# A change to a kernel

A Trainium2 kernel in raw Bass. Each change is traced through the code before it is run; then its result is given, and at the end why.

## The inputs

The reference program's inputs, by name, type and shape:

~~~text
x: float32 [2, 512, 128]
cond_256: float32 [2, 32]
L0_cond_rms_w: float32 [128]
L0_cond_wg_W: float32 [128, 8]
L0_cond_wg_b: float32 [8]
L0_cond_gg_W: float32 [32, 8]
L0_cond_gg_b: float32 [8]
L0_cond_W1: float32 [8, 128, 256]
L0_cond_b1: float32 [8, 256]
L0_cond_W2: float32 [8, 256, 256]
L0_cond_b2: float32 [8, 256]
L0_cond_W3: float32 [8, 256, 128]
L0_cond_b3: float32 [8, 128]
L0_ffn_q_w: float32 [128, 128]
L0_ffn_q_b: float32 [128]
L0_ffn_k_w: float32 [128, 64]
L0_ffn_k_b: float32 [64]
L0_ffn_v_w: float32 [128, 64]
L0_ffn_v_b: float32 [64]
L0_ffn_o_w: float32 [128, 128]
L0_ffn_o_b: float32 [128]
L0_ffn_router_w: float32 [128, 8]
L0_ffn_router_b: float32 [8]
L0_ffn_w1: float32 [8, 128, 256]
L0_ffn_b1: float32 [8, 256]
L0_ffn_w2: float32 [8, 256, 128]
L0_ffn_b2: float32 [8, 128]
L1_cond_Wqkv: float32 [384, 128]
L1_cond_bqkv: float32 [384]
L1_cond_Wout: float32 [128, 128]
L1_cond_bout: float32 [128]
L1_cond_Wc1: float32 [128, 160]
L1_cond_bc1: float32 [128]
L1_cond_Wc2: float32 [16, 128]
L1_cond_bc2: float32 [16]
L1_cond_We1: float32 [128, 32]
L1_cond_be1: float32 [128]
L1_cond_We2: float32 [128, 128]
L1_cond_be2: float32 [128]
L1_cond_ln_g: float32 [128]
L1_cond_ln_b: float32 [128]
L1_ffn_router_w: float32 [16, 128]
L1_ffn_router_b: float32 [16]
L1_ffn_w1: float32 [16, 128, 512]
L1_ffn_b1: float32 [16, 512]
L1_ffn_w2: float32 [16, 512, 128]
L1_ffn_b2: float32 [16, 128]
~~~

## The kernel

This version passes the check below. Parts that the changes do not touch are left out, as marked.

~~~python
import concourse.bass as bass
from concourse import mybir
from contextlib import ExitStack
P = 128
B, S, D = 2, 512, 128
TPB = S // P
NT = B * TPB
EA, MA = 8, 256
EB, MB = 8, 256
EC, MC = 16, 512
CAP = 160
NSLOT = EC * CAP
NST = NSLOT // P
H = 16
HPG = 4
NG = H // HPG
SL = 32
VW = 16
HD = (4, 8)
# ... lines 20 to 31 left out
def places(fields):
    at, out = 0, {}
# ... lines 34 to 39 left out
def build(nc, x_tok_d, xT_d, early_d, late_d, sel_d, wa_d, wb_d, wc_d, out_d):
# ... lines 41 to 43 left out
    with ctx:
# ... lines 45 to 75 left out
        c0 = sb("c0", [P, NT, D])
        y = c0
        work = sb("work", [P, 4608])
        moe = work[:, 0:NT * D].rearrange("p (t d) -> p t d", d=D)
# ... lines 80 to 82 left out
        OT, aoT, tT = work[:, 3072:3584], work[:, 3584:4096], work[:, 4096:4608]
# ... lines 84 to 87 left out
        NV = B * TPB * H * VW
        v_c = sb("v_c", [P, NV + S])
        vaug = v_c[:, 0:NV].rearrange("p (b t h v) -> p b t h v", b=B, t=TPB, h=H)
        cT = v_c[:, NV:NV + S]
# ... lines 92 to 102 left out
        fz = sb("fz", [B, D])
# ... lines 104 to 109 left out
        coh = sb("coh", [P, TPB, H])
        coh2 = sb("coh2", [P, B, TPB, H])
        vsum = sb("vsum", [P, B, P])
# ... lines 113 to 122 left out
        pk_tok = wb[:, :, :].rearrange("p e n -> p (e n)")[:, 0:NST * D].rearrange("p (t d) -> p t d", d=D)
# ... lines 124 to 126 left out
        eo_tok = wb[:, :, :].rearrange("p e n -> p (e n)")[:, 0:NST * D].rearrange("p (t d) -> p t d", d=D)
        got = xT_yT[:, :, :].rearrange("p k (t d) -> p k t d", d=D)
        PS = ctx.enter_context(nc.psum_tensor("PS", [P, 8, 512], F32))
        SLOTS = {"m0": (0, 1), "m1": (1, 2), "s0": (2, 4), "s1": (4, 6), "pv": (6, 7), "mi": (7, 8)}
        full = {s: sem("full_" + s) for s in SLOTS}
        taken = {s: sem("taken_" + s) for s in SLOTS}
# ... lines 133 to 168 left out
        def la(name):
            a, b = LATE_AT[name]
            return late[:, a:b]
        ident = ea("ident")
        filled_at = {}
        def wait_full(eng, key):
            s, n = filled_at[key]
            eng.wait_ge(full[s], n)
            return ps(s)
        def wait_taken(eng, key):
            s, n = filled_at[key]
            eng.wait_ge(taken[s], n)
# ... lines 181 to 227 stand in the diff
                    pe.wait_ge(taken[s], fills[s])
                fills[s] += 1
                filled_at[key] = (s, fills[s])
                return ps(s)
            def filled(last, key):
                last.then_inc(full[filled_at[key][0]], 1)
            def transposes(key, s, tiles, n=P, k=P):
                p = claim(key, s)
# ... lines 236 to 238 left out
                filled(last, key)
            def field(step):
                if step == 0:
                    pe.wait_ge(late_in, 16)
                    p = claim("field0", "mi")
                    mm(p[:, 0:B], la("we1"), ea("cond"), start=True, stop=True)
                    filled(mm(p[:, B:2 * B], la("wc1c"), ea("cond"), start=True, stop=True), "field0")
                elif step == 1:
                    pe.wait_ge(field_rT, 1)
                    p = claim("field1", "mi")
                    filled(mm(p[0:B, 0:P], rT[:, :], la("we2"), start=True, stop=True), "field1")
                elif step == 2:
                    pe.wait_ge(field_fp, 1)
                    p = claim("field2", "mi")
                    filled(nc.tensor.transpose(p[:, 0:B], fz[:, :], ident[0:B, 0:B]), "field2")
                elif step == 3:
                    wait_taken(pe, "field2")
                    p = claim("field3", "mi")
                    filled(mm(p[0:B, :], fpT[:, :], la("pe"), start=True, stop=True), "field3")
                elif step == 4:
                    wait_taken(pe, "field3")
                    p = claim("field4", "mi")
                    for st in range(TPB):
                        last = nc.tensor.transpose(p[:, st * B:(st + 1) * B], fe[:, st * P:(st + 1) * P], ident[0:B, 0:B])
                    filled(last, "field4")
            def attention(L):
                hd = HD[L]
                src = c0 if L == 0 else x1
                def cT_(b):
# ... lines 268 to 271 left out
                    transposes((L, "cT", b), "mi", [src[:, b * TPB + t, :] for t in range(TPB)])
                def qk(b, i):
                    wait_taken(pe, (L, "cT", b))
                    w = la("wqk0") if L == 0 else la(("wq1", "wk1")[i])
                    filled(mm(claim((L, "qk", b, i), "mi"), w, cT, start=True, stop=True), (L, "qk", b, i))
                def v(b):
                    wait_taken(pe, (L, "cT", b))
                    p = claim((L, "v", b), "mi")
                    for t in range(TPB):
                        last = mm(p[:, t * P:t * P + H * hd], cT[:, t * P:(t + 1) * P], la("wv0" if L == 0 else "wv1"),
                                  start=True, stop=True)
                    filled(last, (L, "v", b))
                def tanh(b):
                    filled(mm(claim(("tanh", b), "mi"), la("wc1x"), cT, start=True, stop=True), ("tanh", b))
                def coh_(b):
                    wait_taken(pe, ("tanh", b))
                    p = claim(("coh", b), "mi")
                    for t in range(TPB):
                        last = mm(p[:, t * H:(t + 1) * H], tT[:, t * P:(t + 1) * P], la("wc2"), start=True, stop=True)
                    filled(last, ("coh", b))
                def vsum_(b):
                    wait_taken(pe, (L, "v", b))
                    p = claim(("vsum", b), "mi")
                    for t in range(TPB):
                        last = mm(p[:, 0:P], la("ones"), vaug[:, b, t, :, 0:hd], start=(t == 0), stop=(t == TPB - 1))
                    filled(last, ("vsum", b))
                def stack(G, i):
                    b, g = divmod(G, NG)
                    if G == 0:
                        pe.wait_ge(sel_in, 16 * (L + 1))
                    wait_taken(pe, (L, "qk", b, L))
                    hi, lo = ((kH, kL), (qH, qL))[i] if L else (qH, qL)
                    w = (2, 0)[i]
                    key = (L, "stack", G, i)
# ... lines 306 to 319 stand in the diff
                    pe.wait_ge(MP_ready, L * NGB + G + 1)
                    p = claim((L, "mT", G), "mi")
                    for qt in range(TPB):
                        last = mm(p[:, qt * P:(qt + 1) * P], MP[:, qt, :, :].rearrange("p j s -> p (j s)"), ident_r[:, :],
                                  start=True, stop=True)
                    filled(last, (L, "mT", G))
                def scores(i, jp):
                    G, kt = divmod(i, TPB)
                    if kt == 0 and jp == 0:
                        wait_taken(pe, (L, "mT", G))
                    p = claim((L, "s", i, jp), f"s{jp}")
                    for j in range(2):
                        last = mm(p[:, j, :], Kp[:, G % 3, 2 * jp + j, kt * P:(kt + 1) * P], Qm[:, G % 2, :],
                                  start=True, stop=True)
                    filled(last, (L, "s", i, jp))
                def values(i):
                    G, kt = divmod(i, TPB)
                    b, g = divmod(G, NG)
                    if kt == 0:
                        claim((L, "pv", G), "pv")
                        wait_taken(pe, (L, "v", b))
                    p = ps("pv")
                    for jp in range(2):
                        wait_taken(pe, (L, "s", i, jp))
                    for j in range(HPG):
                        r = 2 * (i % 2) + j // 2
                        last = mm(p[SL * j:SL * j + VW, :], vaug[:, b, kt, g * HPG + j, :], E4[:, r, j % 2, :],
                                  start=(kt == 0), stop=(kt == TPB - 1), tile_position=(0, SL * j))
                    if kt < TPB - 1:
                        last.then_inc(pv_read, 1)
                    else:
                        filled(last, (L, "pv", G))
                def turn(G):
                    wait_taken(pe, (L, "pv", G))
                    transposes((L, "o", G), "mi", [OT[:, q * P:(q + 1) * P] for q in range(TPB)])
                def aoT_(b):
                    if L == 0:
                        wait_taken(pe, (L, "o", (b + 1) * NG - 1))
                    else:
                        pe.wait_ge(ao_ready, b + 1)
                    transposes((L, "aoT", b), "mi", [ao[:, q, :] for q in range(TPB)])
                def proj(b):
                    wait_taken(pe, (L, "aoT", b))
                    if L == 0:
# ... lines 364 to 373 stand in the diff
                    n, src, w = (EB, mlaT, "rb_w") if L == 0 else (EC, yT, "rc_w")
                    for t in range(TPB):
                        T = b * TPB + t
                        last = mm(p[:, t * n:(t + 1) * n], src[:, T * P:(T + 1) * P], la(w), start=True, stop=True)
                    filled(last, (L, "logits", b))
                    if L == 1:
                        pe.wait_ge(ohb_ready, b + 1)
                        pe.wait_ge(consts_b, 2)
                        p = claim(("count", b), "mi")
                        for t in range(TPB):
                            T = b * TPB + t
                            for u in range(T + 1):
                                last = mm(p[:, t * EC:(t + 1) * EC], before_b[:, :] if u == T else ones_b[:, :],
                                          ohb[:, u, :], start=(u == 0), stop=(u == T))
                        filled(last, ("count", b))
                def job(name, *at):
                    if name == "stackK":
                        stack(at[0], 0)
# ... lines 392 to 401 stand in the diff
                    job("maxT", 0)
                    maxima(TPB, 1)
# ... lines 404 to 420 stand in the diff
                a0 = EARLY_AT["cond_rep"][0] + b * P
                last = mm(p[:, b * EA:(b + 1) * EA], early[:, a0:a0 + P], ea("gg"), start=True, stop=True)
            filled(last, "gb")
            pe.wait_ge(xT_in, 16)
            def a_h1(n):
# ... lines 426 to 428 left out
                p = claim(("a1", n), "s0")
                for c in range(2):
                    last = mm(p[:, c, :], wa[:, e, c * P:(c + 1) * P], xT[:, b * S:(b + 1) * S], start=True, stop=True)
                filled(last, ("a1", n))
            def a_h2(n):
                e = n % EA
                wait_taken(pe, ("a1", n))
                p = claim(("a2", n), "s1")
                for c in range(2):
                    for k in range(2):
                        o = MA + k * MA + c * P
                        last = mm(p[:, c, :], wa[:, e, o:o + P], h1[:, k, :], start=(k == 0), stop=(k == 1))
                filled(last, ("a2", n))
            def a_out(n):
                e = n % EA
                wait_taken(pe, ("a2", n))
                p = claim(("a3", n), "m1" if n % 2 else "m0")
                for t in range(TPB):
                    for k in range(2):
                        o = 3 * MA + k * P
                        last = mm(p[:, t * P:(t + 1) * P], h2[:, k, t * P:(t + 1) * P], wa[:, e, o:o + P],
                                  start=(k == 0), stop=(k == 1))
                filled(last, ("a3", n))
            def weights(kind, b, rows):
                pe.wait_ge(cw_ready, (b + 1) if kind == "a" else B + b + 1)
                transposes((kind, "cwT", b), "mi", [cw[:, b * TPB + t, :] for t in range(TPB)], n=EA)
                wait_taken(pe, (kind, "cwT", b))
                p = claim((kind, "bias", b), "pv" if kind == "a" else "mi")
                for t in range(TPB):
                    last = mm(p[:, t * P:(t + 1) * P], cwT[:, t * P:(t + 1) * P], rows[0:EA, :], start=True, stop=True)
                filled(last, (kind, "bias", b))
            a_h1(0)
            pe.wait_ge(gate_w_ready, 1)
            p = claim("gl", "m0")
            for t in range(NT):
                last = mm(p[:, t * EA:(t + 1) * EA], xT[:, t * P:(t + 1) * P], wgs[:, :], start=True, stop=True)
            filled(last, "gl")
# ... lines 466 to 472 stand in the diff
                a_h1(n)
                a_out(n - 1)
# ... lines 475 to 481 stand in the diff
            first["main"]()
            pe.wait_ge(wb_in, 16)
            def b_h1(n):
                b, e = divmod(n, EB)
                p = claim(("b1", n), f"s{n % 2}")
                for c in range(2):
                    last = mm(p[:, c, :], wb[:, e, c * P:(c + 1) * P], mlaT[:, b * S:(b + 1) * S], start=True, stop=True)
                filled(last, ("b1", n))
            def b_out(n):
# ... lines 491 to 493 left out
                p = claim(("b2", n), "m1" if n % 2 else "m0")
                for t in range(TPB):
                    for k in range(2):
                        o = MB + k * P
                        last = mm(p[:, t * P:(t + 1) * P], hb[:, k, t * P:(t + 1) * P], wb[:, e, o:o + P],
# ... lines 499 to 516 stand in the diff
            CT = ("m0", "m1", "pv", "mi")
            for q in range(NST // 4):
                transposes(("pk", q), CT[q % 4], [pk_tok[:, 4 * q + i, :] for i in range(4)])
            for q in range(NST // 4):
                wait_taken(pe, ("pk", q))
            def c_h1(e):
                if e % 4 == 0:
                    pe.wait_ge(wc_in[e // 4], 16)
                p = claim(("c1", e), f"s{e % 2}")
                for c in range(FC):
                    last = mm(p[:, c // 2, (c % 2) * CAP:(c % 2 + 1) * CAP], wc[e][:, c * P:(c + 1) * P],
                              pkT[:, e * CAP:(e + 1) * CAP], start=True, stop=True)
                filled(last, ("c1", e))
            def c_out(e):
                wait_taken(pe, ("c1", e))
                p = claim(("c2", e), "m1" if e % 2 else "m0")
                for c in range(FC):
                    o = MC + c * P
                    last = mm(p[:, 0:CAP], wc[e][:, o:o + P], hC[:, e % 2, c, :], start=(c == 0), stop=(c == FC - 1))
                filled(last, ("c2", e))
# ... lines 537 to 546 left out
        def _(act):
            A = nc.scalar.activation
            def field(step):
                if step == 0:
                    p = wait_full(act, "field0")
                    A(rT[:, :], p[:, 0:B], ACT.Relu, bias=la("be1")).then_inc(field_rT, 1)
                    A(bc1c[:, :], p[:, B:2 * B], ACT.Identity, bias=la("bc1")).then_inc(taken["mi"], 1)
                elif step == 1:
                    act.wait_ge(field_var, 1)
                    A(fsd[:, 1:2], fsd[:, 0:1], ACT.Sqrt).then_inc(field_sd, 1)
                elif step == 3:
# ... lines 558 to 561 left out
            for t in range(NT):
                last = A(moe[:, t, :], x_tok[:, t, :], ACT.Square, accum_out=ssq[:, t:t + 1])
# ... lines 564 to 575 left out
            def attention(L):
                def cT_(b):
                    p = wait_full(act, (L, "cT", b))
                    A(cT, p, ACT.Copy).then_inc(taken["mi"], 1)
                def qk(b, i):
                    p = wait_full(act, (L, "qk", b, i))
                    hi = kH if i else qH
                    A(hi[:, :], p, ACT.Identity, bias=la("bqk0" if L == 0 else ("bq1", "bk1")[i])).then_inc(H_done, 1)
                def tanh(b):
                    p = wait_full(act, ("tanh", b))
                    A(tT, p, ACT.Tanh, bias=bc1c[:, b:b + 1]).then_inc(taken["mi"], 1)
                def coh_(b):
                    wait_taken(act, ("coh", b))
                    A(coh[:, :, :], coh2[:, b, :, :], ACT.Exp, scale=-1.0).then_inc(coh_e, 1)
                def stackK(G, half):
                    p = wait_full(act, (L, "stack", G, 0))
                    for j in (2 * half, 2 * half + 1):
                        r = slice(SL * j, SL * (j + 1))
                        last = A(Kp[r, G % 3, j, :], p[r, :], ACT.Identity, bias=la("minus")[r, :])
                    if half:
                        last.then_inc(taken["mi"], 1)
                def stackQ(G):
                    p = wait_full(act, (L, "stack", G, 1))
                    A(Qs[:, G % 3, :], p, ACT.Copy).then_inc(taken["mi"], 1)
                def exps(i, jp):
                    G, kt = divmod(i, TPB)
                    if jp == 0 and kt != 1 and i:
                        Gu, ku = divmod(i - 2, TPB)
                        act.wait_ge(pv_read, (L * NGB + Gu) * (TPB - 1) + ku + 1)
                    p = wait_full(act, (L, "s", i, jp))
                    A(E4[:, 2 * (i % 2) + jp, :, :], p, ACT.Exp, scale=float(HD[L]) ** -0.5).then_inc(taken[f"s{jp}"], 1)
                def take_values(G):
                    p = wait_full(act, (L, "pv", G))
                    A(OT, p, ACT.Copy).then_inc(taken["pv"], 1)
                def aoT_(b):
                    p = wait_full(act, (L, "aoT", b))
                    A(aoT, p, ACT.Copy).then_inc(taken["mi"], 1)
                def proj(b):
                    if L == 0:
                        p = wait_full(act, ("mla", b))
                        A(mlaT[:, b * S:(b + 1) * S], p, ACT.Identity, bias=la("bo0")).then_inc(taken["mi"], 1)
                    else:
                        p = wait_full(act, ("yT", b))
                        A(yT[:, b * S:(b + 1) * S], p, ACT.Identity, bias=la("bout_col")).then_inc(taken["mi"], 1)
                def logits(b):
# ... lines 621 to 628 left out
                def job(name, *at):
                    if name in ("stackK", "stackK2"):
                        stackK(at[0], int(name == "stackK2"))
                    elif name in ("cT", "qk", "tanh", "coh", "stackQ", "aoT", "proj", "logits"):
                        {"logits": logits, "cT": cT_, "qk": qk, "tanh": tanh, "coh": coh_, "stackQ": stackQ, "aoT": aoT_,
                         "proj": proj}[name](*at)
                def main():
# ... lines 636 to 656 stand in the diff
                p = wait_full(act, ("b1", n))
                e = n % EB
                if n >= 2:
                    wait_full(act, ("b2", n - 2))
                hb = h1 if n % 2 == 0 else h2
                for c in range(2):
# ... lines 663 to 677 stand in the diff
                p = wait_full(act, ("pk", q))
                A(pkT[:, q * 512:(q + 1) * 512], p, ACT.Copy).then_inc(taken[filled_at[("pk", q)][0]], 1)
            for e in range(EC):
                p = wait_full(act, ("c1", e))
                if e >= 2:
                    wait_full(act, ("c2", e - 2))
# ... lines 684 to 693 left out
        def _(dve):
# ... lines 695 to 700 left out
            def wide(ap, n):
                return ap.unsqueeze(2).to_broadcast([ap.shape[0], ap.shape[1], n])
            def top2(E, p_or_l, tiles):
# ... lines 704 to 711 left out
                io = ea("iota")[:, 0:E].unsqueeze(1).to_broadcast([P, len(tiles), E])
# ... lines 713 to 727 left out
            V.tensor_scalar(ssq[:, :], ssq[:, :], 1.0 / D, 1e-6, ALU.mult, ALU.add).then_inc(var_done, 1)
            p = wait_full(dve, "gb")
            pv = p[:, 0:B * EA].rearrange("p (b e) -> p b e", b=B)
            V.tensor_tensor(gbias[:, :, :], pv, ea("gg_b").unsqueeze(1).to_broadcast([P, B, EA]), ALU.add).then_inc(taken["mi"], 1)
            dve.wait_ge(taken["mi"], 1)
            link(V.tensor_tensor(gbias[:, :, :], gbias[:, :, :], ea("wg_b").unsqueeze(1).to_broadcast([P, B, EA]), ALU.add))
# ... lines 734 to 736 left out
            pv = p[:, 0:NT * EA].rearrange("p (t e) -> p t e", e=EA)
            V.tensor_tensor(lg[:, :, 0:EA], pv, wide(rstd[:, :], EA), ALU.mult).then_inc(taken["m0"], 1)
            dve.wait_ge(taken["m0"], 1)
            for b in range(B):
                last = V.tensor_tensor(lg[:, b * TPB:(b + 1) * TPB, 0:EA], lg[:, b * TPB:(b + 1) * TPB, 0:EA],
                                       gbias[:, b, :].unsqueeze(1).to_broadcast([P, TPB, EA]), ALU.add)
# ... lines 743 to 745 left out
            link(V.tensor_tensor(cw[:, :, :], oh[:, 0, :, 0:EA], oh[:, 1, :, 0:EA], ALU.add))
            V.tensor_tensor(cw[:, :, :], cw[:, :, :], pr[:, :, 0:EA], ALU.mult).then_inc(cw_ready, B)
            def h2_out(n):
                p = wait_full(dve, ("a2", n))
                e = n % EA
                for c in range(2):
                    o = EARLY_AT["b2a"][0] + 2 * e + c
                    last = V.tensor_scalar(h2[:, c, :], p[:, c, :], early[:, o:o + 1], 0.0, ALU.add, ALU.max)
                last.then_inc(taken["s1"], 1)
            acc_at = {}
            def combine(kind, n, acc):
# ... lines 757 to 761 left out
                for t in range(TPB):
                    T = b * TPB + t
                    last = V.scalar_tensor_tensor(acc[:, T, :], p[:, t * P:(t + 1) * P], cw[:, T, e:e + 1], acc[:, T, :],
                                                  ALU.mult, ALU.add)
# ... lines 766 to 768 left out
            def weights(kind, b, acc):
                p = wait_full(dve, (kind, "cwT", b))
                V.tensor_copy(cwT[:, :], p[0:EA, :]).then_inc(taken["mi"], 1)
                p = wait_full(dve, (kind, "bias", b))
                V.tensor_copy(acc[:, b * TPB:(b + 1) * TPB, :].rearrange("p t d -> p (t d)"), p).then_inc(
                    taken[filled_at[(kind, "bias", b)][0]], 1)
                wait_taken(dve, (kind, "bias", b))
            def field(step):
                if step == 1:
                    p = wait_full(dve, "field1")
                    V.tensor_tensor(fz[:, :], p[0:B, 0:P], la("be2")[0:B, :], ALU.add).then_inc(taken["mi"], 1)
# ... lines 780 to 782 left out
                    V.tensor_scalar(fsd[:, 0:1], fag[:, 1:2], 1e-5, None, ALU.add).then_inc(field_var, 1)
                elif step == 2:
# ... lines 785 to 787 left out
                    link(V.tensor_tensor(fz[:, :], fz[:, :], la("ln_g")[0:B, :], ALU.mult))
                    V.tensor_tensor(fz[:, :], fz[:, :], la("ln_b")[0:B, :], ALU.add).then_inc(field_fp, 1)
                    p = wait_full(dve, "field2")
                    V.tensor_copy(fpT[:, :], p[:, 0:B]).then_inc(taken["mi"], 1)
                elif step == 3:
# ... lines 793 to 796 left out
                    V.tensor_scalar(fe[:, :], fe[:, :], fsd[:, 3:4], FI, ALU.mult, ALU.mult).then_inc(taken["mi"], 1)
                elif step == 4:
                    p = wait_full(dve, "field4")
                    V.tensor_copy(faT[:, :, :], p[:, 0:TPB * B].rearrange("p (t b) -> p t b", b=B)).then_inc(taken["mi"], 1)
            def attention(L):
                hd = HD[L]
                def qk(b, i):
                    p = wait_full(dve, (L, "qk", b, i))
                    dve.wait_ge(H_done, (b + 1) if L == 0 else B + 2 * b + i + 1)
                    hi, lo = (kH, kL) if i else (qH, qL)
                    bias = la("bqk0" if L == 0 else ("bq1", "bk1")[i])
                    V.scalar_tensor_tensor(lo[:, :], p, bias, hi[:, :], ALU.add, ALU.subtract).then_inc(taken["mi"], 1)
                def v(b):
# ... lines 810 to 813 left out
                    for t in range(TPB):
                        last = V.tensor_tensor(vaug[:, b, t, :, 0:hd], pvv[:, t, :].rearrange("p (h d) -> p h d", d=hd),
                                               la("bv0" if L == 0 else "bv1").rearrange("p (h d) -> p h d", d=hd), ALU.add)
                    last.then_inc(taken["mi"], 1)
                def coh_(b):
                    p = wait_full(dve, ("coh", b))
                    V.tensor_tensor(coh2[:, b, :, :], p[:, 0:TPB * H].rearrange("p (t h) -> p t h", h=H),
                                    la("bc2").unsqueeze(1).to_broadcast([P, TPB, H]), ALU.add).then_inc(taken["mi"], 1)
                def vsum_(b):
                    p = wait_full(dve, ("vsum", b))
                    V.tensor_copy(vsum[:, b, :], p[:, 0:P]).then_inc(taken["mi"], 1)
                    dve.wait_ge(coh_e, b + 1)
                    link(V.tensor_scalar(coh[:, :, :], coh[:, :, :], 1.0, None, ALU.add))
                    link(V.reciprocal(coh[:, :, :], coh[:, :, :]))
                    link(V.tensor_scalar(coh2[:, b, :, :], coh[:, :, :], 1e-8, None, ALU.add))
                    link(V.reciprocal(coh2[:, b, :, :], coh2[:, b, :, :]))
                    link(V.scalar_tensor_tensor(coh2[:, b, :, :], coh[:, :, :], 1.0 - FI, coh2[:, b, :, :], ALU.mult, ALU.mult))
                def maxima(m, half):
                    G, qt = divmod(m, TPB)
                    if G >= NGB:
                        return
                    for j in (2 * half, 2 * half + 1):
                        key = (L, "max", G, qt, j)
                        p = wait_full(dve, key)
                        V.reduce_max(mx[:, G % 2, qt, j:j + 1], p, AX.X).then_inc(taken[filled_at[key][0]], 1)
                def place(G):
# ... lines 840 to 845 left out
                def put_maxima(G):
                    p = wait_full(dve, (L, "mT", G))
                    V.tensor_tensor(Qm[:, G % 2, :], p, Qs[:, G % 3, :], ALU.add).then_inc(taken["mi"], 1)
                def norm(G):
                    b, g = divmod(G, NG)
                    p = wait_full(dve, (L, "o", G))
                    o = p.rearrange("p (t j s) -> p t j s", t=TPB, j=HPG)
                    link(V.reciprocal(rden[:, :, :], o[:, :, :, hd]))
                    if L == 1:
                        link(V.tensor_tensor(rden[:, :, :], rden[:, :, :], coh2[:, b, :, g * HPG:(g + 1) * HPG], ALU.mult))
                    if L == 0 and G == 0:
                        dve.wait_ge(zeroed, 16)
                    a = ao[:, :, :].rearrange("p t (h d) -> p t h d", d=hd)
                    for t in range(TPB):
                        last = V.tensor_tensor(a[:, t, g * HPG:(g + 1) * HPG, :], o[:, t, :, 0:hd], wide(rden[:, t, :], hd),
                                               ALU.mult)
                    last.then_inc(taken["mi"], 1)
                def aoT_(b):
                    if L == 1:
                        wait_taken(dve, (L, "o", (b + 1) * NG - 1))
                        for t in range(TPB):
# ... lines 867 to 877 stand in the diff
                    n, rb = ((EB, "rb_b"), (EC, "rc_b"))[L]
                    p = wait_full(dve, (L, "logits", b))
                    V.tensor_tensor(lg[:, T, 0:n], p[:, 0:TPB * n].rearrange("p (t e) -> p t e", e=n),
                                    la(rb).unsqueeze(1).to_broadcast([P, TPB, n]), ALU.add).then_inc(taken["mi"], 1)
                    wait_taken(dve, (L, "logits", b))
                    if L == 0:
                        softmax8(2 + b, tiles)
                        top2(EB, pr, tiles)
                        link(V.tensor_tensor(rsm[:, T], top8[:, T, 0], top8[:, T, 1], ALU.add))
                        link(V.tensor_scalar(rsm[:, T], rsm[:, T], 1e-8, None, ALU.add))
                        link(V.reciprocal(rsm[:, T], rsm[:, T]))
                        link(V.tensor_tensor(cw[:, T, :], oh[:, 0, T, 0:EB], oh[:, 1, T, 0:EB], ALU.add))
                        link(V.tensor_tensor(cw[:, T, :], cw[:, T, :], pr[:, T, 0:EB], ALU.mult))
                        V.tensor_tensor(cw[:, T, :], cw[:, T, :], wide(rsm[:, T], EB), ALU.mult).then_inc(cw_ready, 1)
                    else:
                        top2(EC, lg, tiles)
                        V.tensor_tensor(ohb[:, T, :], oh[:, 0, T, :], oh[:, 1, T, :], ALU.add).then_inc(ohb_ready, 1)
# ... lines 895 to 897 left out
                        V.tensor_tensor(pr[:, T, :], oh[:, 1, T, :], p, ALU.mult).then_inc(taken["mi"], 1)
# ... lines 899 to 901 left out
                        for k in range(2):
                            last = V.scalar_tensor_tensor(slot[:, k, T], idxf[:, T, k], float(CAP), pos[:, k, T],
                                                          ALU.mult, ALU.add)
                        link(last)
                        link(V.tensor_scalar(kept[:, :, T], pos[:, :, T], float(CAP), None, ALU.is_lt))
                        link(V.tensor_scalar(pos[:, :, T], kept[:, :, T], -2.0 * NSLOT, 2.0 * NSLOT, ALU.mult, ALU.add))
                        link(V.tensor_tensor(pos[:, :, T], pos[:, :, T], slot[:, :, T], ALU.add))
# ... lines 909 to 912 left out
                        link(V.tensor_scalar(gden[:, T], gate[:, 1, T], 1.0, None, ALU.add))
# ... lines 914 to 916 left out
                        link(V.tensor_tensor(gden[:, T], gate[:, 0, T], gate[:, 1, T], ALU.add))
                        link(V.tensor_scalar(gden[:, T], gden[:, T], 1e-9, None, ALU.add))
                        link(V.reciprocal(gden[:, T], gden[:, T]))
                        for k in range(2):
                            last = V.tensor_tensor(gate[:, k, T], gate[:, k, T], gden[:, T], ALU.mult)
                        link(last)
                def job(name, *at):
# ... lines 924 to 932 stand in the diff
                    put_maxima(0)
# ... lines 934 to 950 stand in the diff
            for n in range(1, NAB):
                combine("a", n - 1, c0)
# ... lines 953 to 978 stand in the diff
            for q in range(0, NST // 4, 2):
                p = wait_full(dve, ("pk", q))
                V.tensor_copy(pkT[:, q * 512:(q + 1) * 512], p).then_inc(taken[filled_at[("pk", q)][0]], 1)
            for e in range(EC):
                p = wait_full(dve, ("c2", e))
                o = LATE_AT["b2c"][0] + e
                V.tensor_scalar(eoT[:, e * CAP:(e + 1) * CAP], p[:, 0:CAP], late[:, o:o + 1], None, ALU.add).then_inc(
# ... lines 986 to 990 left out
            for t in range(NT):
                dve.wait_ge(got_in[t], 16 * 2)
                link(V.scalar_tensor_tensor(x1[:, t, :], got[:, 0, t, :], gate[:, 0, t:t + 1], x1[:, t, :], ALU.mult, ALU.add))
                last = V.scalar_tensor_tensor(x1[:, t, :], got[:, 1, t, :], gate[:, 1, t:t + 1], x1[:, t, :], ALU.mult, ALU.add)
# ... lines 995 to 997 left out
        def _(sp):
# ... lines 999 to 1005 left out
            sp.dma_start(packed_d.rearrange("(p r) d -> p (r d)", p=P).rearrange("p (a n) -> p a n", n=512),
                         ao[:, :, :].rearrange("p t d -> p (t d)").unsqueeze(1).to_broadcast([P, NSLOT // P * D // 512, 512])).then_inc(zeroed, 16)
            sp.dma_start(wb[:, :, :], wb_d).then_inc(wb_in, 16)
            wait_taken(sp, ("a3", NAB - 1))
            for q in (0, 1):
                sp.dma_start(wa[:, 4 * q:4 * q + 4, :], wc_d[:, 4 * q:4 * q + 4, :]).then_inc(wc_in[q], 16)
            wait_taken(sp, (1, "pv", B * NG - 1))
# ... lines 1013 to 1024 left out
        def _(pool):
# ... lines 1026 to 1029 left out
            nc.gpsimd.memset(vaug[:, :, :, :, :], 0.0).then_inc(pool_clear, 1)
            pool.wait_ge(pool_clear, 1)
            nc.gpsimd.memset(vaug[:, :, :, :, HD[0]:HD[0] + 1], 1.0).then_inc(clear0, 1)
            wait_full(pool, (0, "stack", B * NG - 1, 1))
# ... lines 1034 to 1049 left out
def kernel(**inputs):
# ... lines 1051 to 1064 left out
    x = a["x"].reshape(B * S, D)
    cond = a["cond_256"]
    q_w = a["L0_ffn_q_w"].reshape(D, H, D // H)[:, :, :HD[0]].reshape(D, H * HD[0])
    q_b = a["L0_ffn_q_b"].reshape(H, D // H)[:, :HD[0]].reshape(-1)
    wqkv, bqkv = a["L1_cond_Wqkv"], a["L1_cond_bqkv"]
    wc1 = a["L1_cond_Wc1"]
    s_, e_ = np.arange(S, dtype=f4), np.arange(0, D, 2, dtype=f4)
    inv = f4(10000.0) ** np.repeat(e_ / f4(D), 2)
# ... lines 1073 to 1100 left out
    for L in range(2):
# ... lines 1102 to 1131 left out
~~~

## The check

Each version is built for the chip and then run in the instruction-level simulator with its race detector on. The run must end, and the outputs must be finite and agree with the reference within bounds. A version can fail by a data race, a semaphore race, a deadlock, NaN or inf, wrong values, a read of memory that it has not written, or a refusal by the build. The simulator fills memory that was never written with NaN and refuses most reads of bytes that still belong to an earlier tile.

## Change 1, to the kernel above

~~~diff
--- before.py
+++ after.py
@@ -181,47 +181,34 @@
         NAB = B * EA
         NGB = B * NG
         STEPS = NGB * TPB
-        def jobs(L, i):
+        AHEAD = TPB + 2
+        def jobs(L, i, place):
             G, kt = divmod(i, TPB)
-            out = []
-            if kt == 0 and G + 2 < NGB:
-                out += [("stackK", G + 2)]
-            if kt == 1 and G + 2 < NGB:
-                out += [("stackK2", G + 2)]
-            if kt == 2:
-                out += [("turn", G - 1)] * (G > 0) + [("stackQ", G + 2)] * (G + 2 < NGB)
-            if kt == 3 and G + 1 < NGB:
-                out += [("maxT", G + 1)]
-            extra = {2: [("cT", 1)], 3: [("v", 1)], 6: [("qk", 1, 0)]}, \
-                {1: [("cT", 1)], 2: [("v", 1)], 3: [("tanh", 1)], 5: [("coh", 1)],
-                 6: [("vsum", 1), ("qk", 1, 0)], 7: [("qk", 1, 1)]}
-            out += extra[L].get(i, [])
-            if i == NG * TPB + 3:
-                out += [("aoT", 0)]
-            if i == NG * TPB + 6:
-                out += [("proj", 0)]
-            if i == STEPS - TPB:
-                out += [("logits", 0)]
-            if i == STEPS - 1 and L == 0:
-                out += [("weights", 0)]
+            more = G + 2 < NGB
+            if place == 0:
+                return {0: [("stackK", G + 2)] * more, 1: [("stackK2", G + 2)] * more, 2: [("turn", G - 1)] * (G > 0),
+                        3: [("maxT", G + 1)] * (G + 1 < NGB)}[kt]
+            out = [("stackQ", G + 2)] * (kt == 1 and more)
+            out += ({2: [("cT", 1)], 3: [("v", 1)], 6: [("qk", 1, 0)]},
+                    {0: [("cT", 1)], 2: [("v", 1)], 3: [("tanh", 1)], 4: [("coh", 1)], 6: [("qk", 1, 0)],
+                     7: [("qk", 1, 1)], 8: [("vsum", 1)]})[L].get(i, [])
+            out += {NG * TPB + 3: [("aoT", 0)], NG * TPB + 4: [("proj", 0)], NG * TPB + 6: [("y", 0)] * L,
+                    STEPS - TPB: [("logits", 0)], STEPS - 1: [("weights", 0)] * (L == 0)}.get(i, [])
             return out
-        def early_jobs(L):
-            out = [[] for _ in range(NAB)]
-            if L == 0:
-                out[9:] = [[("cT", 0)], [("qk", 0, 0)], [("v", 0), ("stackK", 0), ("stackK2", 0)],
-                           [("stackQ", 0), ("stackK", 1), ("stackK2", 1)], [("stackQ", 1), ("max", 0)],
-                           [("max", 1), ("max", 2)], [("max", 3)]]
-            else:
-                out[8:] = [[("cT", 0)], [("qk", 0, 0)], [("qk", 0, 1), ("v", 0)],
-                           [("tanh", 0), ("stackK", 0), ("stackK2", 0)],
-                           [("coh", 0), ("stackQ", 0)], [("vsum", 0), ("stackK", 1), ("stackK2", 1)],
-                           [("stackQ", 1), ("max", 0)], [("max", 1), ("max", 2)]]
-                out[15] += [("max", 3)]
-            return out
+        early_jobs = [{9: [("cT", 0)], 10: [("qk", 0, 0)], 11: [("v", 0), ("stackK", 0), ("stackK2", 0)],
+                       12: [("stackQ", 0), ("max", 0)], 13: [("stackK", 1), ("stackK2", 1), ("max", 1)],
+                       14: [("stackQ", 1), ("max", 2)], 15: [("max", 3)]},
+                      {8: [("cT", 0)], 9: [("qk", 0, 0)], 10: [("qk", 0, 1), ("v", 0)],
+                       11: [("tanh", 0), ("stackK", 0), ("stackK2", 0)], 12: [("coh", 0), ("stackQ", 0), ("max", 0)],
+                       13: [("vsum", 0), ("stackK", 1), ("stackK2", 1), ("max", 1)], 14: [("stackQ", 1), ("max", 2)],
+                       15: [("max", 3)]}]
+        late_jobs = {0: [("turn", NGB - 1)], 1: [("aoT", B - 1)], 2: [("proj", B - 1)], 3: [("logits", B - 1)],
+                     5: [("weights", B - 1)]}
         block = ctx.enter_context(nc.Block())
         @block.tensor
         def _(pe):
             fills = {s: 0 for s in SLOTS}
+            EARLY_SLOTS = ("m0", "pv", "m1", "mi")
             mm = nc.tensor.matmul
             def claim(key, s):
                 if fills[s]:
@@ -306,14 +293,14 @@
                     p = claim(key, "mi")
                     mm(p, sel[:, g, w, :], hi[:, :], start=True, stop=False)
                     filled(mm(p, sel[:, g, w + 1, :], lo[:, :], start=False, stop=True), key)
-                def maxima(m, half):
+                def maxima(m, half, slots=("m0", "m1", "m0", "m1")):
                     G, qt = divmod(m, TPB)
                     if G >= NGB:
                         return
                     if qt == 0 and half == 0:
                         wait_taken(pe, (L, "stack", G, 1))
                     for j in (2 * half, 2 * half + 1):
-                        p = claim((L, "max", G, qt, j), "m1" if j % 2 else "m0")
+                        p = claim((L, "max", G, qt, j), slots[j])
                         filled(mm(p, Qs[:, G % 3, qt * P:(qt + 1) * P], Kp[:, G % 3, j, :], start=True, stop=True),
                                (L, "max", G, qt, j))
                 def place_maxima(G):
@@ -364,10 +351,11 @@
                         filled(mm(claim(("mla", b), "mi"), la("wo0"), aoT, start=True, stop=True), ("mla", b))
                     else:
                         filled(mm(claim(("yT", b), "mi"), la("wout"), aoT, start=True, stop=True), ("yT", b))
-                        p = claim(("y", b), "mi")
-                        for t in range(TPB):
-                            last = mm(p[:, t * P:(t + 1) * P], aoT[:, t * P:(t + 1) * P], la("wout"), start=True, stop=True)
-                        filled(last, ("y", b))
+                def y_(b):
+                    p = claim(("y", b), "mi")
+                    for t in range(TPB):
+                        last = mm(p[:, t * P:(t + 1) * P], aoT[:, t * P:(t + 1) * P], la("wout"), start=True, stop=True)
+                    filled(last, ("y", b))
                 def logits(b):
                     wait_taken(pe, ("mla" if L == 0 else "yT", b))
                     p = claim((L, "logits", b), "mi")
@@ -392,10 +380,10 @@
                     elif name == "stackQ":
                         stack(at[0], 1)
                     elif name == "max":
-                        maxima(at[0], 0)
-                        maxima(at[0], 1)
+                        maxima(at[0], 0, EARLY_SLOTS)
+                        maxima(at[0], 1, EARLY_SLOTS)
                     elif name != "stackK2":
-                        {"logits": logits, "weights": lambda b: weights("b", b, la("b2b")), "cT": cT_, "qk": qk, "v": v, "tanh": tanh, "coh": coh_, "vsum": vsum_, "turn": turn,
+                        {"y": y_, "logits": logits, "weights": lambda b: weights("b", b, la("b2b")), "cT": cT_, "qk": qk, "v": v, "tanh": tanh, "coh": coh_, "vsum": vsum_, "turn": turn,
                          "maxT": place_maxima, "aoT": aoT_, "proj": proj}[name](*at)
                 def main():
                     maxima(TPB, 0)
@@ -404,17 +392,24 @@
                     for i in range(STEPS):
                         scores(i, 0)
                         scores(i, 1)
-                        maxima(i + TPB + 1, 0)
-                        for k in jobs(L, i):
+                        if i == 0:
+                            maxima(TPB + 1, 0)
+                            maxima(TPB + 1, 1)
+                        maxima(i + AHEAD, 0)
+                        for k in jobs(L, i, 0):
                             job(*k)
                         if i:
                             values(i - 1)
-                        maxima(i + TPB + 1, 1)
-                    values(STEPS - 1)
-                    turn(NGB - 1)
-                    aoT_(B - 1)
-                    proj(B - 1)
-                return {"job": job, "main": main}
+                        maxima(i + AHEAD, 1)
+                        for k in jobs(L, i, 1):
+                            job(*k)
+                    if L == 1:
+                        values(STEPS - 1)
+                        turn(NGB - 1)
+                        aoT_(B - 1)
+                        proj(B - 1)
+                        y_(B - 1)
+                return {"job": job, "main": main, "values": values}
             pe.wait_ge(early_in, 16)
             p = claim("gb", "mi")
             for b in range(B):
@@ -466,7 +461,6 @@
             a_h2(0)
             for b in range(B):
                 weights("a", b, ea("b3a"))
-            early0 = early_jobs(0)
             for n in range(1, NAB):
                 if n == EA + 1:
                     first = attention(0)
@@ -475,7 +469,7 @@
                 a_h2(n)
                 if 3 <= n < 8:
                     field(n - 3)
-                for k in early0[n]:
+                for k in early_jobs[0].get(n, []):
                     first["job"](*k)
             a_out(NAB - 1)
             pe.wait_ge(consts_r, 1)
@@ -499,18 +493,17 @@
                                   start=(k == 0), stop=(k == 1))
                 filled(last, ("b2", n))
             second = attention(1)
-            early1 = early_jobs(1)
             b_h1(0)
+            first["values"](STEPS - 1)
             b_h1(1)
-            first["job"]("logits", 1)
             for n in range(NAB):
                 b_out(n)
+                for k in late_jobs.get(n, []):
+                    first["job"](*k)
+                for k in early_jobs[1].get(n, []):
+                    second["job"](*k)
                 if n + 2 < NAB:
                     b_h1(n + 2)
-                if n == 3:
-                    first["job"]("weights", 1)
-                for k in early1[n]:
-                    second["job"](*k)
             second["main"]()
             second["job"]("logits", 1)
             pe.wait_ge(pk_in, 16)
@@ -636,21 +629,24 @@
                     for i in range(STEPS):
                         exps(i, 0)
                         exps(i, 1)
+                        for k in jobs(L, i, 0):
+                            job(*k)
                         if i and i % TPB == 0:
                             take_values(i // TPB - 1)
-                        for k in jobs(L, i):
+                        for k in jobs(L, i, 1):
                             job(*k)
-                    take_values(NGB - 1)
-                    aoT_(B - 1)
-                    proj(B - 1)
-                return {"job": job, "main": main}
-            first, early0 = attention(0), early_jobs(0)
+                    if L == 1:
+                        take_values(NGB - 1)
+                        aoT_(B - 1)
+                        proj(B - 1)
+                return {"job": job, "main": main, "take_values": take_values}
+            first = attention(0)
             act.wait_ge(clear0, 1)
             for n in range(NAB):
                 a_h1(n)
                 if 3 <= n < 8:
                     field(n - 3)
-                for k in early0[n]:
+                for k in early_jobs[0].get(n, []):
                     first["job"](*k)
             first["main"]()
             def b_h1(n):
@@ -663,15 +659,17 @@
                     o = LATE_AT["b1b"][0] + 2 * e + c
                     last = A(hb[:, c, :], p[:, c, :], ACT.Gelu, bias=late[:, o:o + 1])
                 last.then_inc(taken[f"s{n % 2}"], 1)
-            second, early1 = attention(1), early_jobs(1)
-            first["job"]("logits", 1)
+            second = attention(1)
             b_h1(0)
+            first["take_values"](NGB - 1)
             b_h1(1)
             for n in range(NAB):
+                for k in late_jobs.get(n, []):
+                    first["job"](*k)
+                for k in early_jobs[1].get(n, []):
+                    second["job"](*k)
                 if n + 2 < NAB:
                     b_h1(n + 2)
-                for k in early1[n]:
-                    second["job"](*k)
             second["main"]()
             second["job"]("logits", 1)
             for q in range(1, NST // 4, 2):
@@ -867,11 +865,10 @@
                             last = V.scalar_tensor_tensor(ao[:, t, :], vsum[:, b, :], faT[:, t, b:b + 1], ao[:, t, :],
                                                           ALU.mult, ALU.add)
                         last.then_inc(ao_ready, 1)
-                def proj(b):
-                    if L == 1:
-                        p = wait_full(dve, ("y", b))
-                        V.tensor_tensor(y[:, b * TPB:(b + 1) * TPB, :], p.rearrange("p (t d) -> p t d", t=TPB),
-                                        la("bout").unsqueeze(1).to_broadcast([P, TPB, D]), ALU.add).then_inc(taken["mi"], 1)
+                def y_(b):
+                    p = wait_full(dve, ("y", b))
+                    V.tensor_tensor(y[:, b * TPB:(b + 1) * TPB, :], p.rearrange("p (t d) -> p t d", t=TPB),
+                                    la("bout").unsqueeze(1).to_broadcast([P, TPB, D]), ALU.add).then_inc(taken["mi"], 1)
                 def logits(b):
                     tiles = range(b * TPB, (b + 1) * TPB)
                     T = slice(b * TPB, (b + 1) * TPB)
@@ -924,9 +921,8 @@
                     if name == "max":
                         maxima(at[0], 0)
                         maxima(at[0], 1)
-                    elif name in ("logits", "weights", "qk", "v", "coh", "vsum", "turn", "maxT", "aoT", "proj"):
-                        {"logits": logits, "weights": lambda b: weights("b", b, moe), "qk": qk, "v": v, "coh": coh_, "vsum": vsum_, "turn": norm, "maxT": put_maxima, "aoT": aoT_,
-                         "proj": proj}[name](*at)
+                    elif name in ("logits", "weights", "qk", "v", "coh", "vsum", "turn", "maxT", "aoT", "y"):
+                        {"y": y_, "logits": logits, "weights": lambda b: weights("b", b, moe), "qk": qk, "v": v, "coh": coh_, "vsum": vsum_, "turn": norm, "maxT": put_maxima, "aoT": aoT_}[name](*at)
                 def main():
                     place(0)
                     maxima(TPB, 0)
@@ -934,17 +930,23 @@
                     maxima(TPB, 1)
                     for i in range(STEPS):
                         G, kt = divmod(i, TPB)
-                        if kt == TPB - 1 and G + 1 < NGB:
+                        if i == 0:
+                            maxima(TPB + 1, 0)
+                            maxima(TPB + 1, 1)
+                        if kt == TPB - 2 and G + 1 < NGB:
                             place(G + 1)
-                        maxima(i + TPB + 1, 0)
-                        for k in jobs(L, i):
+                        maxima(i + AHEAD, 0)
+                        for k in jobs(L, i, 0):
                             job(*k)
-                        maxima(i + TPB + 1, 1)
-                    norm(NGB - 1)
-                    aoT_(B - 1)
-                    proj(B - 1)
+                        maxima(i + AHEAD, 1)
+                        for k in jobs(L, i, 1):
+                            job(*k)
+                    if L == 1:
+                        norm(NGB - 1)
+                        aoT_(B - 1)
+                        y_(B - 1)
                 return {"job": job, "main": main}
-            first, early0 = attention(0), early_jobs(0)
+            first = attention(0)
             h2_out(0)
             for b in range(B):
                 weights("a", b, c0)
@@ -953,26 +955,25 @@
                 h2_out(n)
                 if 3 <= n < 8:
                     field(n - 3)
-                for k in early0[n]:
+                for k in early_jobs[0].get(n, []):
                     first["job"](*k)
             combine("a", NAB - 1, c0)
             V.tensor_copy(before_b[:, :], la("before")).then_inc(consts_b, 1)
             V.tensor_copy(ones_b[:, :], la("ones")).then_inc(consts_b, 1)
             first["main"]()
             V.memset(vaug[:, :, :, :, HD[1]:HD[1] + 1], 1.0)
-            second, early1 = attention(1), early_jobs(1)
-            first["job"]("logits", 1)
+            second = attention(1)
             for n in range(NAB):
                 combine("b", n, moe)
-                if n == 3:
-                    first["job"]("weights", 1)
+                for k in late_jobs.get(n, []):
+                    first["job"](*k)
                 if n % EB == EB - 1:
                     b = n // EB
                     T = slice(b * TPB, (b + 1) * TPB)
                     dve.wait_ge(*acc_at["b", n])
                     link(V.scalar_tensor_tensor(moe[:, T, :], moe[:, T, :], 0.3, c0[:, T, :], ALU.mult, ALU.add))
                     V.tensor_tensor(x1[:, T, :], moe[:, T, :], x_tok[:, T, :], ALU.add).then_inc(x1_ready, 1)
-                for k in early1[n]:
+                for k in early_jobs[1].get(n, []):
                     second["job"](*k)
             second["main"]()
             second["job"]("logits", 1)
~~~

### Trace

1. Hunks in order.
 - `jobs(L, i, place)` splits loop jobs into place 0 (before `values`) and place 1 (after). `stackQ` moves to kt 1, the `extra` indices change, and `proj` moves to NG*TPB+4. `AHEAD = 6`. `early_jobs` and `late_jobs` become tables.
 - PE: `EARLY_SLOTS` puts early maxima in m0, pv, m1, mi. `y_` is split from `proj`. The main loop runs `maxima(i + AHEAD)`, with m = 5 inserted at i = 0. Layer 0's tail leaves `main` for the b loop.
 - ACT: place-0 jobs come before `take_values`, place 1 after. The tail moves, and jobs precede `b_h1(n + 2)`.
 - DVE: `place(G+1)` moves to kt 2, `y_` replaces `proj`, and the tail moves.
 - Buffers touched include Kp, Qs, Qm, mx, MP, OT, cT, mlaT, `taken`/`full` of every slot.

2. Coverage of the maxima. Early jobs give m = 0..3 and `maxima(TPB, ...)` gives 4. The added calls at i = 0 give 5, and i + 6 gives 6 onward. DVE has the same sequence. At i = 4G+1 the index is 4(G+1)+3, so all of G+1 is reduced before `place(G + 1)` at i = 4G+2. Nothing is missing.

3. Does the moved `stackQ` overwrite live Qs? `stackQ(G+2)` writes Qs[(G+2)%3], which is group G-1's. `put_maxima(G-1)` read it at i = 4(G-2)+3, and its release of mi precedes later mi fills. The first reader of the new data is `maxima(4(G+2), 0)` at i = 4G+2, behind `wait_taken(pe, (L, "stack", G, 1))`. Closed by that release for the overwrite, and by that wait for the new data.

4. Kp and Qm. `stackK(G+2)` writes group G-1's Kp at i = 4G after `wait_full` of a stack issued behind that group's last scores. The Trainium skill's TensorE page says MATMULs complete in program order, so those reads are over. `put_maxima(G+1)` likewise waits for an mT issued after the scores of G-1. Both hold.

5. E4. `exps` skips its pv_read wait when kt is 1, and depends on `take_values(G-1)` standing before `exps(4G+1)`. ACT at i = 4G now runs exps, place 0, `take_values`, place 1. The `wait_full` on pv still comes before `exps(4G+1)`, which is enough.

6. Early slots: at n = 12 in layer 0, `max 0` claims m0, pv, m1, mi in turn. DVE releases through `taken[filled_at[key][0]]`, so the release follows the slot. The a-phase bias already released pv. At n = 13 `stack(1, 0)` claims mi after DVE frees max j = 3, with no reverse dependence on ACT in between.

7. The order of mi fills in the main loop needs more care, because one fill is held across two steps. PE at kt 0 does `job("stackK", G+2)`, so `stack` claims mi. ACT's `stackK(G, half)` copies two heads each time and has:
 `if half: last.then_inc(taken["mi"], 1)`.
 Half 0 runs at kt 0, and half 1 is the job `stackK2`, listed at kt 1, place 0. From i = 4G to i = 4G+1, mi is therefore occupied, and the release comes only after `exps(4G+1, 0)` and `exps(4G+1, 1)` on ACT's queue.

8. Question: does any new place-1 job claim mi at kt 0 while a stackK is pending? The old extras at 1, 2, 3, 5, 6, 7, 19, 22 all had kt other than 0. Only `logits` at i = 28 had kt 0, where G + 2 = 9 is not below NGB = 8 and no stackK exists. The new table has proj at NG*TPB+4 = 20, and for layer 1 cT at 0, coh at 4, vsum at 8.

9. Layer 0 by hand. NG = 4, NGB = 8, STEPS = 32. First trips: i = 0 has stackK(2) and no place-1 job. i = 1 has stackK2(2), then stackQ(2). i = 2 has cT(1), i = 3 has maxT(1) then v(1), and i = 6 has turn(0) then qk(1, 0). At each of these mi is already free or is freed by an engine that is not blocked. qk(1, 0) follows stackQ(3) at i = 5, so qH is not overwritten early. i = 18 has turn(3), and i = 19 has maxT(5) then aoT(0), whose wait on ("o", 3) DVE satisfies.

10. Now i = 20: G = 5, kt = 0, and `more` is 7 < 8, true.
 PE: scores(20), maxima(26, 0), place 0 `stackK(7)` fills mi (call this fill f), values(19), maxima(26, 1), place 1 `proj(0)`. `wait_taken(pe, (0, "aoT", 0))` is met by ACT's step 19. Then `claim(("mla", 0), "mi")` executes `pe.wait_ge(taken[s], fills[s])`, which is taken[mi] >= f.
 ACT: exps(20), stackK(7) half 0 with no increment, `take_values(4)`, then place 1 `proj(0)`: `wait_full(act, ("mla", 0))`.
 PE waits for the release of f. ACT waits for the mla fill that PE has not issued. The release is `stackK2(7)`, at i = 21 on ACT, behind that same wait.

11. Can another engine raise taken[mi] to f? DVE at i = 20 runs maxima(26) on m0/m1. Its place-0 stackK and place-1 proj are not in its `job` table, so it releases no mi fill. Fills before f were each released once, because every `claim` on mi waits for the full count. Nothing else supplies the increment, so the cycle closes on every schedule.

12. Layer 1 has the same shape sooner: at i = 0 PE does stackK(2), then cT(1) claims mi, while ACT waits for the cT fill before reaching stackK2(2). It would stall there too, but layer 0 is reached first.

13. Remaining places, briefly. The late tail matches across engines: PE issues `first["values"](STEPS - 1)` between `b_h1(0)` and `b_h1(1)`, and ACT has `take_values(NGB - 1)` in the same position. `logits(1)` at n = 3 waits for mlaT of b = 1, before `b_h1(8)` is issued at n = 6. `x1` for b = 0 is made after combine 7, ahead of cT(0) at n = 8. The wait for x1 inside `cT_` is in left-out lines.

14. Weighing: the one certain fault is the PE/ACT cycle at layer 0, i = 20, over slot mi held by the half-drained stackK. It does not depend on timing. No earlier race or unwritten read appeared in the printed lines. The forecast is a deadlock.

Verdict before the run: it deadlocks (chance of passing: 3 in 100).

### Result

The version deadlocked.

~~~text
DeadlockException: Deadlock detected!
simulate(): machine quiescent with 31 timeline(s) still parked — deadlock:
  core 0 I-1062: parked on SemWait { wait: SyncWait { sync_type: semaphore, id: 111, ant_name: Some("taken_mi"), wait_mode: sem_ge_imm, wait_value: Some(44), wait_reg: None }, receive_overhead_ns: 29 }
  core 0 I-3013: parked on SemWait { wait: SyncWait { sync_type: semaphore, id: 105, ant_name: Some("full_mi"), wait_mode: sem_ge_imm, wait_value: Some(45), wait_reg: None }, receive_overhead_ns: 8 }
[cut]
~~~

## Trying a fix

Step 10 found it: `proj(0)` waits for `taken_mi` 44, the `stackK(7)` fill, while ACT waits for `full_mi` 45. Step 12's layer 1 jobs move off kt 0 too. The `vaug` memset, no longer behind `norm(NGB - 1)`, would race `values(STEPS - 1)`; it moves behind it.

~~~diff
--- before.py
+++ after.py
@@ -191,7 +191,7 @@
             out = [("stackQ", G + 2)] * (kt == 1 and more)
             out += ({2: [("cT", 1)], 3: [("v", 1)], 6: [("qk", 1, 0)]},
-                    {0: [("cT", 1)], 2: [("v", 1)], 3: [("tanh", 1)], 4: [("coh", 1)], 6: [("qk", 1, 0)],
-                     7: [("qk", 1, 1)], 8: [("vsum", 1)]})[L].get(i, [])
-            out += {NG * TPB + 3: [("aoT", 0)], NG * TPB + 4: [("proj", 0)], NG * TPB + 6: [("y", 0)] * L,
+                    {1: [("cT", 1)], 2: [("v", 1)], 3: [("tanh", 1)], 5: [("coh", 1)], 6: [("qk", 1, 0)],
+                     7: [("qk", 1, 1)], 9: [("vsum", 1)]})[L].get(i, [])
+            out += {NG * TPB + 3: [("aoT", 0)], NG * TPB + 5: [("proj", 0)], NG * TPB + 6: [("y", 0)] * L,
                     STEPS - TPB: [("logits", 0)], STEPS - 1: [("weights", 0)] * (L == 0)}.get(i, [])
             return out
@@ -962,5 +962,4 @@
             V.tensor_copy(ones_b[:, :], la("ones")).then_inc(consts_b, 1)
             first["main"]()
-            V.memset(vaug[:, :, :, :, HD[1]:HD[1] + 1], 1.0)
             second = attention(1)
             for n in range(NAB):
@@ -968,4 +967,6 @@
                 for k in late_jobs.get(n, []):
                     first["job"](*k)
+                if n == 0:
+                    V.memset(vaug[:, :, :, :, HD[1]:HD[1] + 1], 1.0)
                 if n % EB == EB - 1:
                     b = n // EB
~~~

At kt 1, ACT runs `stackK2` before every place-1 job, so `mi` is released before `proj`, `cT`, `coh` or `vsum` is awaited. The memset follows the wait for the last `turn` and still precedes layer 1's `v(0)`. The main risk is a buffer shared in left-out lines: `b_h1(0)` now writes `h1` before `values(STEPS - 1)` is known to be done. A pass is more likely than not. Chance of passing: 77 in 100.

The patched version passed the check.

The run confirms that the patched version ends without a deadlock or a race the simulator reports; it was not run on a chip. The patch cures the cycle and keeps the rest of the change. It puts `proj` and layer 1's `cT`, `coh` and `vsum` one step later than the change had them, which returns layer 1's `cT` and `coh` to their old steps 1 and 5. The memset hunk was not run alone, so its need rests on the code; any place after layer 0's last `turn` and before layer 1's `v(0)` would serve.

## Why change 1 failed

The deciding rule comes from the code: each queue runs in order, and a claim needs the previous fill's release. Before the change, the only extra at a kt 0 step was `logits` at i = 28, where no stackK is pending; `proj` stood at `NG * TPB + 6`. A chip would hang too; the Trainium skill's page on debugging hangs lists an unsatisfiable set of semaphore waits as a cause.

The memset has its own rule: one engine's compute write needs a wait that covers another engine's last read of its bytes. `norm(NGB - 1)` at the end of layer 0's `main` supplied that wait, and the change moved it out.

The trace in hindsight. The forecast was right, for the real cause. Step 10 decided it, and step 11 closed it by finding no other source for the increment; the trace left f unnumbered.

Step 12's layer 1 stall was not run, because layer 0 stops first. It follows from the same code, and the patched version leaves no such extra at 0, 4 or 8.

Step 13 left the wait in `cT_` open as an unprinted line. The trace also did not test DVE's `vaug` memset after `first["main"]()` against the moved `first["values"](STEPS - 1)`. By the code these are unordered: no wait of DVE in `main` depends on those matmuls, they wait for nothing that follows the memset, and they read `vaug[:, b, kt, g * HPG + j, :]`, all `VW` columns. Layer 0 takes nothing from the column that the memset writes, so the fault would be a data race and not a wrong value. The deadlock came first, so no run showed it. Step 14's "the one certain fault" is therefore false: the memset race, and the layer 1 stall of step 12, stand in the code as well.

To carry over. When jobs are rescheduled over a slot whose fill is released in a later loop step, list each step at which the slot is still held. For each job that claims the slot there, check that the engine that owes the release can reach it without waiting for anything that the claiming queue issues only after the claim. When a loop's tail is moved away, check also which later writes relied on its waits.
